# A change to a kernel

A Trainium2 kernel in raw Bass. Each change is traced through the code before it is run; then its result is given, and at the end why.

## The inputs

From the reference program:

~~~python
kernel_name = 'mk_decoder_preln_d1_seqx_r2_2d5325'
~~~

The reference program's inputs, by name, type and shape:

~~~text
x: float32 [4, 2048, 512]
ctx_1024: float32 [4, 128, 512]
mask_BxS2_bf1: bool [4, 128]
L0_attn_qkv_w: float32 [1536, 512]
L0_attn_qkv_b: float32 [1536]
L0_attn_out_w: float32 [512, 512]
L0_attn_out_b: float32 [512]
L0_xattn_Wq: float32 [512, 512]
L0_xattn_bq: float32 [512]
L0_xattn_Wk: float32 [512, 512]
L0_xattn_bk: float32 [512]
L0_xattn_Wv: float32 [512, 512]
L0_xattn_bv: float32 [512]
L0_xattn_Wo: float32 [512, 512]
L0_xattn_bo: float32 [512]
L0_ffn_Win: float32 [512, 64]
L0_ffn_bin_: float32 [64]
L0_ffn_W1: float32 [64, 16]
L0_ffn_b1: float32 [64, 16]
L0_ffn_W2: float32 [64, 16]
L0_ffn_b2: float32 [64]
L0_ffn_Wout: float32 [64, 512]
L0_ffn_bout: float32 [512]
~~~

## The kernel

This version passes the check below. Parts that the changes do not touch are left out, as marked.

~~~python
from contextlib import ExitStack
import numpy as np
import concourse.bass as bass
from concourse import mybir
F32 = mybir.dt.float32
F32R = mybir.dt.float32r
F16 = mybir.dt.float16
U8 = mybir.dt.uint8
ALU = mybir.AluOpType
ACT = mybir.ActivationFunctionType
AX = mybir.AxisListType
P = 128
D = 512
DK = D // P
R = 4
S = 2048
H = 16
DH = D // H
C = 128
TILES = S // P
SCALE = DH ** -0.5
EPS = 1e-5
# ... lines 23 to 26 left out
M = 64
INNER = 16
PAIRS = INNER // 2
PASSES = ((0, 0), (0, 1), (1, 0))
def wait(eng, sem, count):
    if isinstance(count, int) and count <= 0:
        return
    eng.wait_ge(sem, count)
def wait_each(eng, *pairs):
    pairs = [(sem, count if isinstance(count, int) else eng.snap(count)) for sem, count in pairs]
    for sem, count in pairs:
        wait(eng, sem, count)
# ... lines 39 to 45 stand in the diff
        step(j, j % 2)
# ... lines 47 to 51 left out
def is_step(j, n):
    return isinstance(j, int) and j == n
def has(j, shift=0):
    return not isinstance(j, int) or 0 <= j + shift < TILES
STAGES = 3
TB_TURNS = [("x", 0), ("x", 1), ("x", 2), ("x", 3), ("a", 0), ("a", 1), ("a", 2), ("a", 3)]
def first_block(nc, x_in, ctx_in, mask_in, x1_dram, st_dram, w_in, b_in, scratch, keep):
    with ExitStack() as stack:
        def sb(name, shape, dt=F32):
# ... lines 61 to 67 stand in the diff
            wk = [sb0(f"wk{h}", [P, DK, D], F32R) for h in range(2)]
            ctxT = [sb0(f"ctxT{h}", [P, DK, R * C], F32R) for h in range(2)]
            ctx = sb0("ctx", [P, R, D])
# ... lines 71 to 81 left out
        qk = sb("qk", [P, 2, R, D])
        xres = [sb(f"xres{p}", [P, R, D]) for p in range(2)]
# ... lines 84 to 86 left out
        aT = [[sb(f"aT{b}_{h}", [P, DK, P], F32R) for h in range(2)] for b in range(2)]
        x = [keep["x_tile"], sb("x_tile1", [P, R, D])]
        prod_pool = sb("prod_pool", [P, 2, D])
# ... lines 90 to 100 stand in the diff
        fill = sb("fill", [P, 1])
        w_first = sb("w_first", [P, 3, D])
        wv = xT[1]
# ... lines 104 to 108 left out
        stats = sb("stats", [P, R, 6])
        mv = sb("mv", [P, R, 2])
# ... lines 111 to 114 left out
        tb = [stack.enter_context(nc.psum_tensor(f"tb{i}", [P, 512], F32)) for i in range(2)]
# ... lines 116 to 122 stand in the diff
        res_done = sem("res_done")
        xt_psum, xt_hi, xt_lo = sem("xt_psum"), sem("xt_hi"), sem("xt_lo")
        qkv_psum, qkv_sb = sem("qkv_psum"), sem("qkv_sb")
        qk_mul, qk_sum, top_done, sub_done, exp_done, tot_done, rcp_done, prob_done = (
# ... lines 127 to 131 left out
        out_psum, x1_done = sem("out_psum"), sem("x1_done")
# ... lines 133 to 135 left out
        p_hi, p_lo = sem("w_hi"), sem("w_lo")
# ... lines 137 to 143 left out
        vscale = keep["vscale"]
# ... lines 145 to 148 left out
        first = [(w_in["wv"], wv[0][:, :, :], wv[1][:, :, :]), (w_in["wk"], wk[0][:, :, :], wk[1][:, :, :]),
                 chunk(0), chunk(1), chunk(2), (w_in["wout"], wout[0][:, :, :], wout[1][:, :, :])]
        QKV_PIECE = (2, 3, 4)
        SLOT, USE = (0, 1, 2, 0, 1, 0), (1, 1, 1, 2, 2, 3)
# ... lines 153 to 166 stand in the diff
                    for z in range(2)], keep["wf"], stage_wf)]
# ... lines 168 to 173 left out
        def _(sp):
# ... lines 175 to 206 left out
            def step(j, p):
# ... lines 208 to 212 left out
                if has(j, 2):
                    at = rows(j + 2)
# ... lines 215 to 234 stand in the diff
                    sp.dma_start(x1_dram[:, at, :].rearrange("t p d -> p t d"),
                                 xres[1 - p][:, :, :]).then_inc(x1_out[1 - p], 16)
# ... lines 237 to 247 stand in the diff
                base = 8 * a + 4 * (t - 2)
                wait(pool, prob_done, a + 1)
                wait(pool, qkv_sb, N_QKV * (a + 1))
# ... lines 251 to 266 left out
            def step(j, p):
# ... lines 268 to 275 left out
                    pool.wait_ge(in_bout, 16)
# ... lines 277 to 282 stand in the diff
                if has(j, -2):
                    wait(pool, var1_done, j - 1)
                    nc.gpsimd.tensor_tensor(st[p][:, :, 1], vare1[:, :], half[:, :], ALU.pow).then_inc(rstd1_done, 1)
                if has(j):
                    wait(pool, ssq_done, R * (j - 1))
                    if isinstance(j, int):
                        wait(pool, x1_out[p], 16 * (j // 2))
                    else:
                        wait(pool, x1_out[p], 8 * (j - p))
                    wait_x(pool, j, p, 0)
# ... lines 293 to 298 stand in the diff
                pool.wait_ge(shift_ready, 1)
                pool.wait_ge(p_lo, 2)
                for k in range(DK):
                    last = nc.gpsimd.tensor_tensor(raw[SLOT[n]][:, k, :], raw[SLOT[n]][:, k, :], shift[:, c, :], ALU.add)
# ... lines 303 to 311 left out
        def _(pe):
# ... lines 313 to 336 left out
            def step(j, p):
# ... lines 338 to 344 left out
                def attn_T(t):
                    if not has(j, -1):
                        return
                    a = j - 1
                    if t < 2:
                        wait(pe, attn_dve, 2 * a + t + 1)
                    else:
                        wait(pe, attn_pool, 2 * a + t - 1)
                    n = TB_TURNS.index(("a", t))
                    turn_free(n)
                    transpose_row(n % 2, attn, t).then_inc(at_psum, 1)
# ... lines 356 to 364 left out
                if is_step(j, -1):
# ... lines 366 to 371 left out
                    key_products(2)
# ... lines 373 to 378 stand in the diff
                for t in range(R):
                    products(j, p, R + t)
                    xn_T(t)
                attn_T(0)
# ... lines 383 to 445 left out
        def _(act):
            def step(j, p):
                def a_hi(t):
                    if not has(j, -1):
                        return
                    a = j - 1
                    wait(act, at_psum, R * a + t + 1)
                    wait(act, out_psum, R * a + t - 1)
                    nc.scalar.activation(aT[t % 2][0][:, :, :].rearrange("p k n -> p (k n)"),
                                         tb[TB_TURNS.index(("a", t)) % 2][:, :], ACT.Copy).then_inc(at_hi, 1)
# ... lines 456 to 464 left out
                def take(g):
# ... lines 466 to 474 left out
                    dst = v[:, t, :] if c == 2 else qk[:, c, t, :]
                    nc.scalar.activation(dst, qb[g % 4][:, :], ACT.Copy,
                                         scale=SCALE if c == 0 else 1.0).then_inc(qkv_sb, 1)
                def first_hi(n):
                    act.wait_ge(in_raw[SLOT[n]], 16 * USE[n])
# ... lines 480 to 504 stand in the diff
                    b = j - 2
                    wait(act, x1_done, R * b + t + 1)
                    wait(act, var1_done, b)
                    nc.scalar.activation(unused[:, t, :], xres[p][:, t, :], ACT.Copy,
                                         accum_out=sum1[:, t:t + 1]).then_inc(sum1_done, 1)
                def x1_mean():
                    if not has(j, -2):
                        return
                    b = j - 2
                    wait(act, sum1_done, R * (b + 1))
                    if isinstance(j, int):
                        wait(act, st_out[p], 16 * (b // 2))
                    else:
                        wait(act, st_out[p], 8 * (b - p))
                    nc.scalar.activation(st[p][:, :, 0], sum1[:, :], ACT.Copy, scale=-1.0 / D).then_inc(mean1_done, 1)
                def x1_square(t):
                    if not has(j, -2):
                        return
                    b = j - 2
                    wait(act, mean1_done, b + 1)
                    nc.scalar.activation(unused[:, t, :], xres[p][:, t, :], ACT.Square, bias=st[p][:, t, 0:1],
                                         accum_out=ssq[:, t:t + 1]).then_inc(ssq_done, 1)
                def x1_variance():
                    if not has(j, -2):
                        return
                    b = j - 2
                    wait(act, ssq_done, R * (b + 1))
                    wait(act, rstd1_done, b)
                    nc.scalar.activation(vare1[:, :], ssq[:, :], ACT.Copy, scale=1.0 / D, bias=EPS).then_inc(var1_done, 1)
                if is_step(j, -1):
                    act.wait_ge(in_bkv, 32)
                    for m in range(DK):
# ... lines 537 to 542 stand in the diff
                take(1)
# ... lines 544 to 561 left out
                x1_square(0)
                x1_square(1)
                if is_step(j, 0):
# ... lines 565 to 574 stand in the diff
                x1_variance()
                if is_step(j, -1):
                    first_hi(3)
                    for r in range(R):
                        act.wait_ge(v_trans, r + 1)
                        nc.scalar.activation(vparts[:, r, 0, :], (tb + ob)[r][:, :], ACT.Copy).then_inc(v_h, 1)
                if is_step(j, 0):
                    first_hi(4)
# ... lines 583 to 593 stand in the diff
            act.dma_start(mask8[:, :], mask_in.rearrange("b c -> (b c)").rearrange("(o n) -> o n", o=1).to_broadcast([P, R * C])
# ... lines 595 to 600 stand in the diff
            def step(j, p):
# ... lines 602 to 662 left out
                def weigh_mul(t):
                    if not has(j, -1):
                        return
                    wait(dve, prob_done, a + 1)
                    wait(dve, qkv_sb, N_QKV * (a + 1))
                    wait(dve, attn_dve, 2 * a + t)
                    nc.vector.tensor_tensor(prod[:, :, :].rearrange("p s (h d) -> p (s h) d", d=DH),
                                            v[:, :, :].rearrange("p s (h d) -> p (s h) d", d=DH),
                                            bcast(prob[:, t, :, :].rearrange("p s h -> p (s h)"), DH),
                                            ALU.mult).then_inc(pv_mul, 1)
                def weigh_sum(t):
                    if not has(j, -1):
                        return
                    wait(dve, pv_mul, 2 * a + t + 1)
                    nc.vector.tensor_tensor(prod[:, 0:2, :], prod[:, 0:2, :], prod[:, 2:4, :],
                                            ALU.add).then_inc(pv_half, 1)
                    wait(dve, pv_half, 2 * a + t + 1)
                    wait(dve, at_psum, R * (a - 1) + t + 1)
                    nc.vector.tensor_tensor(attn[:, t, :], prod[:, 0, :], prod[:, 1, :],
                                            ALU.add).then_inc(attn_dve, 1)
                def a_lo(t):
                    if not has(j, -1):
                        return
                    wait(dve, at_hi, R * a + t + 1)
                    nc.vector.tensor_tensor(aT[t % 2][1][:, :, :].rearrange("p k n -> p (k n)"),
                                            tb[TB_TURNS.index(("a", t)) % 2][:, :],
                                            aT[t % 2][0][:, :, :].rearrange("p k n -> p (k n)").bitcast(F32),
                                            ALU.subtract).then_inc(at_lo, 1)
# ... lines 691 to 699 left out
                def take_x1(t):
                    if not has(j, -1):
                        return
                    wait(dve, out_psum, R * a + t + 1)
# ... lines 704 to 723 stand in the diff
                                            ALU.subtract).then_inc(p_lo, 1)
                if is_step(j, -1):
# ... lines 726 to 731 left out
                    nc.vector.tensor_tensor(shift[:, :, :], shift[:, :, :], w_first[:, :, :], ALU.subtract).then_inc(shift_ready, 1)
                    stats_of(0, 1)
# ... lines 734 to 739 stand in the diff
                    first_lo(1)
# ... lines 741 to 752 left out
                if is_step(j, -1):
                    first_lo(2)
                    value_scale(3)
# ... lines 756 to 763 stand in the diff
                    first_lo(4)
                if is_step(j, -1):
# ... lines 766 to 774 left out
                a_lo(2)
                take_x1(1)
                score_sum(3)
                a_lo(3)
# ... lines 779 to 791 stand in the diff
                nc.vector.tensor_scalar(mask[:, :], mask8[:, :], -1.0, 1.0, ALU.mult, ALU.add).then_inc(mask_inv, 1)
                dve.wait_ge(mask_inv, 1)
                nc.vector.tensor_scalar(maskfill[:, :], mask[:, :], fill[:, 0:1], None, ALU.mult).then_inc(mask_rows, 1)
# ... lines 795 to 843 left out
TURNS = [turn for t in range(R) for turn in slot_turns(t)]
TURNS_OVER = {
    "pv": lambda j, i: 4 * j + i,
    "aT": lambda j, i: 4 * j + i - 1,
# ... lines 848 to 855 stand in the diff
# ... lines 856 to 867 left out
# ... lines 868 to 874 stand in the diff
# ... lines 875 to 881 left out
    step, kind, i = RING[at]
    return kind, TURNS_OVER[kind](step, i)
def cross_block(nc, x1_dram, st_dram, scratch, w_in, b_in, out, keep):
    with ExitStack() as stack:
        def sb(name, shape, dt=F32):
            return stack.enter_context(nc.sbuf_tensor(name, shape, dt))
        def sem(name):
# ... lines 889 to 897 stand in the diff
        ones = sb("ones", [P, P], F32R)
        kt = sb("kt", [P, 2, DK, C], F32R)
# ... lines 900 to 910 stand in the diff
# ... lines 911 to 923 left out
        ring = [stack.enter_context(nc.psum_tensor(f"ring{i}", [P, 512], F32)) for i in range(4)]
        psum = {k: sem(f"psum_{k}") for k in TURNS_OVER}
        taken = {k: sem(f"taken_{k}") for k in TURNS_OVER}
        hi = {k: sem(f"hi_{k}") for k in ("xT", "x2T", "aT", "pT", "q")}
        in_small = sem("in_small")
        consts, k_zero = sem("c_consts"), sem("k_zero")
        x1_in = keep["x1_in"]
        k_in, v_in = sem("k_in"), [sem("v_in0"), sem("v_in1")]
        xm_done, xn_done, res_done = (sem(f"c_{n}") for n in ("xm", "xn", "res"))
# ... lines 933 to 937 left out
# ... lines 938 to 944 stand in the diff
        block = stack.enter_context(nc.Block())
        @block.sync
        def _(sp):
            def load_ctx(j, p):
                row = j // 4
                rows = [row * P]
                rows = rows if isinstance(j, int) else [sp.snap(first) for first in rows]
                wait_each(sp, (scored, 16 * j), (psum["pv"], 4 * (j - 1)))
                sp.dma_start(kt[:, :, :, :].bitcast(F32), k_flat[bass.ds(rows[0], P), :, :, :]).then_inc(k_in, 16)
                sp.dma_start(fill[:, :].bitcast(F32), mask_flat[bass.ds(rows[0], P), :]).then_inc(k_in, 16)
                sp.dma_start(v[:, p, :, :], v_flat[bass.ds(rows[0], P), :, :]).then_inc(v_in[p], 16)
# ... lines 956 to 964 left out
            def store(j, p, t):
                at = tokens((j - 2) * (R * P) + t * P, P)
# ... lines 967 to 975 stand in the diff
                    store(j - 1, 1 - p, 3)
                for t in range(R - 1):
                    if active(j, "out", t):
# ... lines 979 to 984 stand in the diff
# ... lines 985 to 987 left out
# ... lines 988 to 1005 stand in the diff
                    over = TURNS_OVER["x2T"](j, t)
                    pp, tt = tile_at(t, 3, j % 2)
                    at = xn2[:, over % 2, :]
                    wait(pool, var2_done, over)
# ... lines 1010 to 1012 left out
                    else:
                        wait(pool, psum["x2T"], over - 2)
                        nc.gpsimd.tensor_tensor(at, x2[pp][:, tt, :], mv2[:, 0:1].to_broadcast([P, D]),
                                                ALU.subtract).then_inc(x2m_done, 1)
                        wait(pool, x2m_done, over)
# ... lines 1018 to 1023 stand in the diff
# ... lines 1024 to 1042 left out
        def _(pe):
# ... lines 1044 to 1057 left out
            def step(j, p):
                def scores(t):
                    if not has(j):
# ... lines 1061 to 1067 stand in the diff
                    for i in range(4):
                        part = slice(DH * i, DH * (i + 1))
                        nc.tensor.matmul(sc[i][:, :], ones[part, :],
                                         fill[part, :].rearrange("p (o c) -> p o c", o=1).to_broadcast([DH, 4, C]),
# ... lines 1072 to 1090 left out
                def attn_T(t, j=j):
                    if not active(j, "aT", t):
                        return
                    wait(pe, taken["pv"], TURNS_OVER["aT"](j, t))
                    transpose_tile(bank(j, ("aT", t)), attn).then_inc(psum["aT"], 1)
# ... lines 1096 to 1106 left out
                def out_proj(t, j=j):
                    if not active(j, "wo", t):
                        return
                    wait(pe, taken["aT"], TURNS_OVER["wo"](j, t))
                    dst = bank(j, ("wo", t))
                    product(dst[:, :], [([aT[0][:, k, :], aT[1][:, k, :]], [wo[0][:, k, :], wo[1][:, k, :]])
                                        for k in range(DK)]).then_inc(psum["wo"], 1)
# ... lines 1114 to 1120 stand in the diff
                        return
                    over = TURNS_OVER["pv"](j, t)
                    pp = (j - (t == 0)) % 2
                    wait(pe, taken["pT"], 4 * over)
# ... lines 1125 to 1138 left out
                def ffn_in(n):
# ... lines 1140 to 1149 left out
                    product(sc[number][:, cols], [([win[0][:, k, :], win[1][:, k, :]],
                                                   [x2T[0][:, k, cols], x2T[1][:, k, cols]])
                                                  for k in range(DK)]).then_inc(psum["s"], 1)
                def queries(m):
# ... lines 1154 to 1160 stand in the diff
                                        for k in range(DK)]).then_inc(psum["q"], 1)
# ... lines 1162 to 1225 left out
        def _(act):
# ... lines 1227 to 1229 left out
            def step(j, p):
# ... lines 1231 to 1266 left out
                def attn_hi(t, j=j):
                    if not active(j, "aT", t):
                        return
                    wait(act, psum["wo"], TURNS_OVER["wo"](j, t) - 1)
                    take_hi(j, "aT", t, aT[0][:, :, :])
                def norm_hi(i):
# ... lines 1273 to 1279 stand in the diff
                        return
                    if t == 3:
                        wait(act, psum["s"], j)
                    tok = slice((t + 1) % 4 * P, ((t + 1) % 4 + 1) * P)
# ... lines 1284 to 1329 left out
                prob_hi(j, 13)
# ... lines 1331 to 1337 stand in the diff
                for m in range(DK):
# ... lines 1339 to 1341 left out
                    if m == 3:
# ... lines 1343 to 1350 stand in the diff
            def take_lo(j, kind, i, dst, hi_part):
                wait(dve, hi[kind], TURNS_OVER[kind](j, i))
                src = ring[bank_of(j, (kind, i))][:, :]
                nc.vector.tensor_tensor(dst, src, hi_part, ALU.subtract).then_inc(taken[kind], 1)
            def step(j, p):
# ... lines 1356 to 1425 left out
                    nc.vector.tensor_tensor(x2[pw][:, tw, :], ring[bank_of(j, ("wo", t))][:, :], xr[pw][:, tw, :],
                                            ALU.add).then_inc(taken["wo"], 1)
# ... lines 1428 to 1523 left out
                prob_lo(j, 13)
# ... lines 1525 to 1531 stand in the diff
                                                   in1=hinge[:, 1, :], op0=ALU.mult, op1=ALU.add).then_inc(hinge_ready, 1)
# ... lines 1533 to 1545 left out
def build_program(nc, x, ctx, mask, w, b, out, debug_x1=None):
    x1_dram = debug_x1 if debug_x1 is not None else nc.dram_tensor("x1_scratch", [R, S, D], F32).ap()
    st_dram = nc.dram_tensor("st_scratch", [R, S, 2], F32).ap()
    scratch = {"k": nc.dram_tensor("k_scratch", [R, P, 2, DK, C], F32).ap(),
               "v": nc.dram_tensor("v_scratch", [R, C, 2, D], F16).ap(),
               "mask": nc.dram_tensor("mask_scratch", [R, P, C], F32).ap()}
    with ExitStack() as stack:
        def sb(name, shape, dt=F32):
            return stack.enter_context(nc.sbuf_tensor(name, shape, dt))
# ... lines 1555 to 1570 stand in the diff
    import concourse.bacc as bacc
# ... lines 1572 to 1574 left out
    def dram(name, array):
        arrays[name] = np.ascontiguousarray(array)
        return nc.dram_tensor(name, arrays[name].shape, mybir.dt.from_np(arrays[name].dtype),
# ... lines 1578 to 1593 left out
    ctx = dram("in_ctx", given["ctx_1024"])
    mask = dram("in_mask", given["mask_BxS2_bf1"].view(np.uint8))
# ... lines 1596 to 1598 left out
~~~

## The check

Each version is built for the chip and then run in the instruction-level simulator with its race detector on. The run must end, and the outputs must be finite and agree with the reference within bounds. A version can fail by a data race, a semaphore race, a deadlock, NaN or inf, wrong values, a read of memory that it has not written, or a refusal by the build. The simulator fills memory that was never written with NaN and refuses most reads of bytes that still belong to an earlier tile.

## Change 1, to the kernel above

~~~diff
--- before.py
+++ after.py
@@ -39,7 +39,7 @@
 def bcast(ap, n):
     return ap.rearrange("p (a b) -> p a b", b=1).to_broadcast([ap.shape[0], ap.shape[1], n])
 def run_steps(eng, step, last=TILES - 1):
-    for j in range(-1, last + 1):
+    for j in range(last + 1):
         step(j, j % 2)
 def run_self_steps(eng, step):
     for j in (-1, 0, 1, 2):
@@ -61,7 +61,14 @@
             return stack.enter_context(nc.sbuf_tensor(name, shape, dt))
         def sem(name):
             return stack.enter_context(nc.semaphore(name))
-        ident, wqkv, bout = keep["ident"], keep["wqkv"], keep["bout"]
+        ident, wqkv = keep["ident"], keep["wqkv"]
+        with ExitStack() as early:
+            stage_w = [early.enter_context(nc.sbuf_tensor(f"stage_w{h}", [P, DK, D], F32)) for h in range(2)]
+        with ExitStack() as early:
+            q_first = [early.enter_context(nc.sbuf_tensor(f"q_first{h}", [P, DK, R * P], F32R)) for h in range(2)]
+        keep["q"] = q_first
+        xT = [[sb(f"xT0_{h}", [P, DK, R * P], F32R) for h in range(2)]]
+        bout = sb("bout", [P, D])
         with ExitStack() as early:
             def sb0(name, shape, dt=F32):
                 return early.enter_context(nc.sbuf_tensor(name, shape, dt))
@@ -90,11 +97,11 @@
         wout = [None, sb("wout1", [P, DK, D], F32R)]
         wout[0] = sb("wout0", [P, DK, D], F32R)
         xn = sb("xn", [P, R, D])
-        xT = [[sb(f"xT{p}_{h}", [P, DK, R * P], F32R) for h in range(2)] for p in range(2)]
+        xT.append([sb(f"xT1_{h}", [P, DK, R * P], F32R) for h in range(2)])
         with ExitStack() as early:
             raw = [early.enter_context(nc.sbuf_tensor("raw0", [P, DK, D], F32)), raw1, raw2]
         unused = sb("unused", [P, DK, D])
-        st = [sb(f"st{p}", [P, R, 2]) for p in range(2)]
+        st = keep["st_self"]
         sum1, ssq, vare1 = sb("sum1", [P, R]), sb("ssq", [P, R]), sb("vare1", [P, R])
         bkv = sb("bkv", [P, 2, DK])
         rvs = sb("rvs", [P, DK])
@@ -116,7 +123,7 @@
         qb = [stack.enter_context(nc.psum_tensor(f"qb{i}", [P, 512], F32)) for i in range(4)]
         ob = [stack.enter_context(nc.psum_tensor(f"ob{i}", [P, 512], F32)) for i in range(2)]
         x_in_sem = [keep["x_in"], sem("x_in1")]
-        x1_out = [sem(f"x1_out{p}") for p in range(2)]
+        x1_out = keep["x1_out"]
         consts, fill_set = sem("consts"), sem("fill_set")
         bn_done, mv_done, var_done, rstd_done, nmr_done, xn_done = (
             sem("bn_done"), sem("mv_done"), sem("var_done"), sem("rstd_done"), sem("nmr_done"), sem("xn_done"))
@@ -153,14 +160,17 @@
         FREED = (0, 0, 0, 1, 2, 4)
         sum1_done, mean1_done, ssq_done, var1_done, rstd1_done = (
             sem("sum1_done"), sem("mean1_done"), sem("ssq_done"), sem("var1_done"), sem("rstd1_done"))
-        st_out = [sem(f"st_out{p}") for p in range(2)]
+        st_out = keep["st_out"]
+        in_bq, last_stats = sem("in_bq"), sem("last_stats")
+        x0m_done, x0n_done, x0_psum, x0_hi, x0_lo = (sem(f"x0_{n}") for n in ("m", "n", "psum", "hi", "lo"))
+        q0_psum, q0_hi, q0_lo = sem("q0_psum"), sem("q0_hi"), sem("q0_lo")
         N_QKV = 3 * R
         in_w = [sem(f"in_w{i}") for i in range(4)]
         w_hi, w_lo = sem("cw_hi"), sem("cw_lo")
         blocks = "(k p) n -> p k n"
         stage_win, stage_wf = xn[:, :, 0:2 * M], xn[:, :, 2 * M:2 * M + P]
-        pieces = [([(qk[:, 0, :, :], w_in["wq"].rearrange(blocks, p=P))], keep["wq"], qk[:, 0, :, :]),
-                  ([(qk[:, 1, :, :], w_in["wo"].rearrange(blocks, p=P))], keep["wo"], qk[:, 1, :, :]),
+        pieces = [([(stage_w[0][:, :, :], w_in["wq"].rearrange(blocks, p=P))], keep["wq"], stage_w[0]),
+                  ([(stage_w[1][:, :, :], w_in["wo"].rearrange(blocks, p=P))], keep["wo"], stage_w[1]),
                   ([(stage_win[:, :, M * z:M * z + M], w_in["win"].rearrange(blocks, p=P)) for z in range(2)],
                    keep["win"], stage_win),
                   ([(stage_wf[M * z:M * z + M, :, :], w_in["wf"].rearrange("m (k n) -> m k n", k=DK))
@@ -215,20 +225,23 @@
                     wait_each(sp, (xn_done, R * (j + 1)), (res_done, j + 1))
                     sp.dma_start(x[p][:, :, :],
                                  x_in[:, at, :].rearrange("t p d -> p t d")).then_inc(x_in_sem[p], 16)
-                if is_step(j, TILES):
-                    sp.wait_ge(qk_sum, R * TILES)
+                if is_step(j, TILES - 1):
+                    sp.wait_ge(qkv_psum, N_QKV * (TILES - 1))
                     sp.wait_ge(xt_psum, R * TILES)
-                    for n, (loads, _, _) in enumerate(pieces):
-                        for dst, part in loads:
-                            sp.dma_start(dst, part).then_inc(in_w[n], 16)
+                    for n in (0, 1):
+                        sp.dma_start(*pieces[n][0][0]).then_inc(in_w[n], 16)
+                    sp.wait_ge(xn_done, R * (TILES - 1))
                     sp.wait_ge(res_done, TILES - 1)
                     for q in range(2):
-                        sp.wait_ge(x1_out[q], 16 * ((TILES - 2) // 2))
-                        sp.wait_ge(st_out[q], 16 * ((TILES - 2) // 2))
+                        sp.wait_ge(x1_out[q], 16 * (R // 2))
+                        sp.wait_ge(st_out[q], 16 * (R // 2))
                     sp.dma_start(x[0][:, :, :],
                                  x1_dram[0, 0:R * P, :].rearrange("(t p) d -> p t d", p=P)).then_inc(keep["x1_in"], 16)
                     sp.dma_start(keep["st"][:, :, :],
                                  st_dram[0, 0:R * P, :].rearrange("(t p) c -> p t c", p=P)).then_inc(keep["x1_in"], 16)
+                    for n in (2, 3):
+                        for dst, part in pieces[n][0]:
+                            sp.dma_start(dst, part).then_inc(in_w[n], 16)
                 if has(j, -1):
                     at = rows(j - 1)
                     wait(sp, x1_done, R * j)
@@ -237,11 +250,10 @@
                 if has(j, -2):
                     at = rows(j - 2)
                     wait(sp, rstd1_done, j - 1)
+                    if is_step(j, TILES + 1):
+                        sp.wait_ge(mean1_done, TILES)
                     sp.dma_start(st_dram[:, at, :].rearrange("t p c -> p t c"), st[p][:, :, :]).then_inc(st_out[p], 16)
             run_self_steps(sp, step)
-            for p in range(2):
-                sp.wait_ge(x1_out[p], 16 * (TILES // 2))
-                sp.wait_ge(st_out[p], 16 * (TILES // 2))
         @block.gpsimd
         def _(pool):
             def weigh(a, t):
@@ -277,6 +289,8 @@
                 if is_step(j, 1):
                     pool.wait_ge(m_out, 16)
                     pool.wait_ge(k_out, 16 * 2 * R)
+                if is_step(j, TILES):
+                    first_norm()
                 if has(j, -1):
                     weigh(j - 1, 2)
                     weigh(j - 1, 3)
@@ -293,6 +307,16 @@
                     for t in range(R):
                         last = nc.gpsimd.tensor_tensor(xres[p][:, t, :], x[p][:, t, :], bout[:, :], ALU.add)
                     last.then_inc(res_done, 1)
+            def first_norm():
+                pool.wait_ge(keep["x1_in"], 32)
+                pool.wait_ge(res_done, TILES)
+                pool.wait_ge(xn_done, R * TILES)
+                for i in range(R):
+                    nc.gpsimd.tensor_tensor(x[1][:, i, :], x[0][:, i, :], keep["st"][:, i, 0:1].to_broadcast([P, D]),
+                                            ALU.add).then_inc(x0m_done, 1)
+                    pool.wait_ge(x0m_done, i + 1)
+                    nc.gpsimd.tensor_tensor(x[1][:, i, :], x[1][:, i, :], keep["st"][:, i, 1:2].to_broadcast([P, D]),
+                                            ALU.mult).then_inc(x0n_done, 1)
             def shift_weights(c):
                 n = QKV_PIECE[c]
                 pool.wait_ge(in_raw[SLOT[n]], 16 * USE[n])
@@ -373,6 +397,36 @@
                     xn_T(3)
                     key_products(3)
                     value_back()
+                    return
+                def first_norm_T(i):
+                    pe.wait_ge(x0n_done, i + 1)
+                    pe.wait_ge(qkv_sb, N_QKV * (TILES - 1) + 2 * R + i + 1)
+                    for k in range(DK):
+                        last = nc.tensor.transpose(qb[i][:, k * P:(k + 1) * P], x[1][:, i, k * P:(k + 1) * P], ident[:, :])
+                    last.then_inc(x0_psum, 1)
+                def first_queries(m):
+                    pe.wait_ge(x0_lo, R)
+                    pe.wait_ge(w_lo, 1)
+                    ms = slice(m * P, (m + 1) * P)
+                    n = 0
+                    for k in range(DK):
+                        for a, b in PASSES:
+                            last = nc.tensor.matmul(qb[m][:, :], keep["wq"][a][:, k, ms], xT[1][b][:, k, :],
+                                                    start=(n == 0), stop=(n == 11))
+                            n += 1
+                    last.then_inc(q0_psum, 1)
+                if is_step(j, TILES):
+                    for i in range(R):
+                        first_norm_T(i)
+                    first_queries(0)
+                    first_queries(1)
+                    first_queries(2)
+                    attn_T(0)
+                    first_queries(3)
+                    output_projection(j, 0)
+                    for t in range(1, R):
+                        attn_T(t)
+                        output_projection(j, t)
                     return
                 for g in range(4):
                     products(j, p, g)
@@ -480,25 +534,30 @@
                     if n in QKV_PIECE:
                         act.wait_ge(w_fixed, QKV_PIECE.index(n) + 1)
                     nc.scalar.activation(first[n][1], raw[SLOT[n]][:, :, :], ACT.Copy).then_inc(p_hi, 1)
-                def split_hi(n):
-                    if not is_step(j, TILES):
-                        return
+                def split_hi(n, k=None):
                     loads, (whi, _), staging = pieces[n]
                     act.wait_ge(in_w[n], 16 * len(loads))
-                    act.wait_ge(qkv_psum, N_QKV * TILES)
-                    for k in range(DK):
-                        if n == 1:
-                            last = nc.scalar.activation(whi[:, k, :], staging[:, k, :], ACT.Copy,
-                                                        scale=keep["vscale"][:, k:k + 1])
-                        elif k == 0:
-                            last = nc.scalar.activation(whi, staging, ACT.Copy)
-                    last.then_inc(w_hi, 1)
+                    act.wait_ge(qkv_psum, N_QKV * (TILES - 1) + R * min(n + 1, 3))
+                    if n == 1:
+                        nc.scalar.activation(whi[:, k, :], staging[:, k, :], ACT.Copy,
+                                             scale=keep["vscale"][:, k:k + 1]).then_inc(w_hi, 1)
+                    else:
+                        nc.scalar.activation(whi, staging[:, :, :], ACT.Copy).then_inc(w_hi, 1)
                 if is_step(j, -1):
                     for k in range(DK):
                         act.wait_ge(trans, k + 1)
                         nc.scalar.activation(ctxT[0][:, k, :], qb[k][:, :], ACT.Copy).then_inc(t_hi, 1)
                     first_hi(0)
                     first_hi(1)
+                def first_norm_hi(i):
+                    act.wait_ge(x0_psum, i + 1)
+                    nc.scalar.activation(xT[1][0][:, :, i * P:(i + 1) * P], qb[i][:, :], ACT.Copy).then_inc(x0_hi, 1)
+                def first_queries_hi(m):
+                    act.wait_ge(in_bq, 16)
+                    act.wait_ge(q0_psum, m + 1)
+                    act.wait_ge(w_lo, 1 + DK)
+                    nc.scalar.activation(q_first[0][:, m, :], qb[m][:, :], ACT.Identity,
+                                         bias=keep["bq"][:, m:m + 1]).then_inc(q0_hi, 1)
                 def x1_sum(t):
                     if not has(j, -2):
                         return
@@ -537,6 +596,31 @@
                         act.wait_ge(v_prod, m + 1)
                         nc.scalar.activation(vT[:, m, :], qb[m][:, :], ACT.Identity, bias=bkv[:, 1, m:m + 1]
                                              ).then_inc(v_sb, 1)
+                if is_step(j, TILES):
+                    x1_sum(0)
+                    x1_sum(1)
+                    x1_sum(2)
+                    for i in range(R):
+                        first_norm_hi(i)
+                    x1_sum(3)
+                    x1_mean()
+                    x1_square(0)
+                    x1_square(1)
+                    first_queries_hi(0)
+                    x1_square(2)
+                    x1_square(3)
+                    x1_variance()
+                    first_queries_hi(1)
+                    split_hi(2)
+                    first_queries_hi(2)
+                    a_hi(0)
+                    split_hi(3)
+                    first_queries_hi(3)
+                    for t in range(1, R):
+                        a_hi(t)
+                    return
+                if is_step(j, TILES + 1):
+                    return
                 take(0)
                 x1_sum(0)
                 x1_sum(1)
@@ -565,10 +649,10 @@
                     for m in range(DK):
                         act.wait_ge(k_masked, m + 1)
                         nc.scalar.activation(khi[:, m, :], kT[:, m, :], ACT.Copy).then_inc(k_hi, 1)
-                split_hi(0)
-                split_hi(1)
                 for t in range(R):
                     take(R + t)
+                    if is_step(j, TILES - 1) and t == 2:
+                        split_hi(0)
                     x_hi(t)
                     if t < 2:
                         x1_square(t + 2)
@@ -583,11 +667,11 @@
                     first_hi(5)
                 if is_step(j, 1):
                     act.wait_ge(v_out, 16 * 2 * R)
-                split_hi(2)
-                split_hi(3)
                 for t in range(R):
                     a_hi(t)
                     take(2 * R + t)
+                    if is_step(j, TILES - 1):
+                        split_hi(1, t)
                 if has(j):
                     wait(act, sub_done, j + 1)
                     nc.scalar.activation(prob[:, :, :, :], prob[:, :, :, :], ACT.Exp).then_inc(exp_done, 1)
@@ -595,6 +679,7 @@
                           ).then_inc(in_mask, 16)
             for i, name in enumerate(("bk", "bv")):
                 act.dma_start(bkv[:, i, :], b_in[name]).then_inc(in_bkv, 16)
+            act.dma_start(keep["bq"][:, :], b_in["bq"]).then_inc(in_bq, 16)
             run_self_steps(act, step)
         @block.vector
         def _(dve):
@@ -704,20 +789,39 @@
                     wait(dve, res_done, a + 1)
                     nc.vector.tensor_tensor(xres[1 - p][:, t, :], ob[t % 2][:, :], xres[1 - p][:, t, :],
                                             ALU.add).then_inc(x1_done, 1)
-                def split_lo(n):
-                    if not is_step(j, TILES):
-                        return
+                def split_lo(n, k=None):
                     _, (whi, wlo), staging = pieces[n]
-                    dve.wait_ge(w_hi, n + 1)
-                    for k in range(DK):
-                        if n == 1:
-                            last = nc.vector.scalar_tensor_tensor(out=wlo[:, k, :], in0=staging[:, k, :],
-                                                                  scalar=keep["vscale"][:, k:k + 1],
-                                                                  in1=whi[:, k, :].bitcast(F32),
-                                                                  op0=ALU.mult, op1=ALU.subtract)
-                        elif k == 0:
-                            last = nc.vector.tensor_tensor(wlo, staging, whi.bitcast(F32), ALU.subtract)
-                    last.then_inc(w_lo, 1)
+                    if n == 1:
+                        dve.wait_ge(w_hi, 1 + k + 1)
+                        nc.vector.scalar_tensor_tensor(out=wlo[:, k, :], in0=staging[:, k, :],
+                                                       scalar=keep["vscale"][:, k:k + 1],
+                                                       in1=whi[:, k, :].bitcast(F32),
+                                                       op0=ALU.mult, op1=ALU.subtract).then_inc(w_lo, 1)
+                    else:
+                        dve.wait_ge(w_hi, 1 if n == 0 else DK + n)
+                        nc.vector.tensor_tensor(wlo, staging[:, :, :], whi.bitcast(F32), ALU.subtract).then_inc(w_lo, 1)
+                def first_norm_lo(i):
+                    dve.wait_ge(x0_hi, i + 1)
+                    tok = slice(i * P, (i + 1) * P)
+                    nc.vector.tensor_tensor(xT[1][1][:, :, tok], qb[i][:, :].rearrange("p (k n) -> p k n", n=P),
+                                            xT[1][0][:, :, tok].bitcast(F32), ALU.subtract).then_inc(x0_lo, 1)
+                def first_queries_lo(m):
+                    dve.wait_ge(q0_hi, m + 1)
+                    nc.vector.scalar_tensor_tensor(out=q_first[1][:, m, :], in0=qb[m][:, :], scalar=keep["bq"][:, m:m + 1],
+                                                   in1=q_first[0][:, m, :].bitcast(F32),
+                                                   op0=ALU.add, op1=ALU.subtract).then_inc(q0_lo, 1)
+                def last_stats_of(t):
+                    dve.wait_ge(x1_done, R * a + t + 1)
+                    dve.wait_ge(var_done, TILES)
+                    nc.vector.bn_stats(stats[:, t, :], xres[1 - p][:, t, :]).then_inc(last_stats, 1)
+                    dve.wait_ge(last_stats, 2 * t + 1)
+                    nc.vector.bn_aggr(mv[:, t, :], stats[:, t, :]).then_inc(last_stats, 1)
+                def last_variance():
+                    dve.wait_ge(last_stats, 2 * R)
+                    dve.wait_ge(st_out[1 - p], 16 * (TILES // 2 - 1))
+                    nc.vector.tensor_scalar(st[1 - p][:, :, 0], mv[:, :, 0], -1.0, None, ALU.mult).then_inc(mean1_done, 1)
+                    dve.wait_ge(rstd1_done, TILES - 1)
+                    nc.vector.tensor_scalar(vare1[:, :], mv[:, :, 1], EPS, None, ALU.add).then_inc(var1_done, 1)
                 def first_lo(n):
                     dve.wait_ge(p_hi, n + 1)
                     nc.vector.tensor_tensor(first[n][2], raw[SLOT[n]][:, :, :], first[n][1].bitcast(F32),
@@ -734,6 +838,36 @@
                     variance_of(0)
                 if is_step(j, 1):
                     dve.wait_ge(k_out, 16 * 2 * R)
+                if is_step(j, TILES):
+                    softmax_norm()
+                    for i in range(R):
+                        first_norm_lo(i)
+                    weigh_mul(0)
+                    weigh_sum(0)
+                    first_queries_lo(0)
+                    weigh_mul(1)
+                    a_lo(0)
+                    weigh_sum(1)
+                    first_queries_lo(1)
+                    first_queries_lo(2)
+                    take_x1(0)
+                    last_stats_of(0)
+                    a_lo(1)
+                    first_queries_lo(3)
+                    split_lo(2)
+                    split_lo(3)
+                    take_x1(1)
+                    a_lo(2)
+                    last_stats_of(1)
+                    take_x1(2)
+                    a_lo(3)
+                    last_stats_of(2)
+                    take_x1(3)
+                    last_stats_of(3)
+                    last_variance()
+                    return
+                if is_step(j, TILES + 1):
+                    return
                 softmax_norm()
                 shift_mean()
                 if is_step(j, -1):
@@ -756,8 +890,8 @@
                 score_mul(1)
                 x_lo(2)
                 score_sum(1)
-                split_lo(0)
-                split_lo(1)
+                if is_step(j, TILES - 1):
+                    split_lo(0)
                 x_lo(3)
                 if is_step(j, 0):
                     keys_lo()
@@ -779,13 +913,14 @@
                 softmax_top()
                 if is_step(j, 0):
                     first_lo(5)
-                split_lo(2)
-                split_lo(3)
                 if has(j, 2):
                     stats_of(j + 2, 2)
                 take_x1(2)
                 if has(j, 2):
                     variance_of(j + 2)
+                if is_step(j, TILES - 1):
+                    for k in range(DK):
+                        split_lo(1, k)
                 take_x1(3)
             def mask_tiles():
                 dve.wait_ge(in_mask, 16)
@@ -848,8 +983,8 @@
     "wo": lambda j, i: 4 * j + i - 1,
     "x2T": lambda j, i: 4 * j + i - 2,
     "pT": lambda j, i: 16 * j + i + 1,
-    "xT": lambda j, i: 4 * (j + 1) + i + 1,
-    "q": lambda j, i: 4 * (j + 1) + i + 1,
+    "xT": lambda j, i: 4 * j + i + 1,
+    "q": lambda j, i: 4 * j + i + 1,
     "s": lambda j, i: j,
     "out": lambda j, i: 4 * (j - 2) + i + 1,
 }
@@ -868,7 +1003,7 @@
 ENDING = [(END, "pT", 14), (END, "pT", 15), (TILES, "aT", 0), (END, "x2T", 3), (TILES, "pv", 0), (TILES, "wo", 0),
           (TILES, "aT", 1), (TILES, "x2T", 0), (TILES, "wo", 1), (TILES, "x2T", 1), (TILES, "x2T", 2)]
 ENDING += [(j, "out", i) for j in (TILES, TILES + 1) for i in range(R)]
-RING = [(j, kind, i) for j in range(-1, TILES) for kind, i in TURNS
+RING = [(j, kind, i) for j in range(TILES) for kind, i in TURNS
         if active(j, kind, i) and (j, kind, i) not in ENDING] + ENDING
 PLACE = {turn: n for n, turn in enumerate(RING)}
 def bank_of(j, turn):
@@ -889,9 +1024,14 @@
             return stack.enter_context(nc.semaphore(name))
         ident, vscale = keep["ident"], keep["vscale"]
         wq, wo, win, wf = keep["wq"], keep["wo"], keep["win"], keep["wf"]
+        q = keep["q"]
+        for h in range(2):
+            sb(f"q_place{h}", [P, DK, 4 * P])
         bo = sb("bo", [P, D])
+        xr = [sb(f"xr{p}", [P, R, D]) for p in range(2)]
+        x2 = [sb(f"x2_{p}", [P, R, D]) for p in range(2)]
         bf = sb("bf", [P, D])
-        bq = sb("bq", [P, DK])
+        bq = keep["bq"]
         bin_ = sb("bin", [P, 1])
         hinge = sb("hinge", [P, 3, PAIRS])
         b2 = sb("b2", [P, 1])
@@ -900,11 +1040,8 @@
         fill = sb("fillrows", [P, C], F32R)
         v = sb("v_c", [C, 2, 2, D], F16)
         x1, st = keep["x_tile"], keep["st"]
-        xr = [sb(f"xr{p}", [P, R, D]) for p in range(2)]
-        x2 = [sb(f"x2_{p}", [P, R, D]) for p in range(2)]
         xn = sb("xn_c", [P, R, D])
         xT = [sb(f"xT_c{h}", [P, DK, 4 * P], F32R) for h in range(2)]
-        q = [sb(f"q{h}", [P, DK, 4 * P], F32R) for h in range(2)]
         prob = sb("prob_c", [P, H, C])
         pT = [sb(f"pT{h}", [C, H, P], F16) for h in range(2)]
         attn = sb("attn_c", [P, D])
@@ -938,7 +1075,7 @@
         stored = [[sem(f"stored{p}_{t}") for t in range(R)] for p in range(2)]
         small = [(bo[:, :], b_in["bo"].rearrange("(o n) -> o n", o=1).to_broadcast([P, D])),
                  (bf[:, :], b_in["bf"].rearrange("(o n) -> o n", o=1).to_broadcast([P, D])),
-                 (bq[:, :], b_in["bq"]), (bin_[0:M, :], b_in["bin"]), (bin_[M:2 * M, :], b_in["bin"]),
+                 (bin_[0:M, :], b_in["bin"]), (bin_[M:2 * M, :], b_in["bin"]),
                  (b2[0:M, :], b_in["b2"])]
         small += [(hinge[M * z:M * z + M, n, :], b_in[name][z]) for n, name in enumerate(("w1", "b1", "w2"))
                   for z in range(2)]
@@ -967,9 +1104,10 @@
                 wait(sp, taken["out"], TURNS_OVER["out"](j, t))
                 sp.dma_start(out_flat[at, :], x2[p][:, t, :]).then_inc(stored[p][t], 16)
             def step(j, p):
-                if has(j, 1) and not is_step(j, -1):
+                if has(j, 1):
                     at = tokens((j + 1) * (R * P), R * P)
-                    wait_each(sp, (xn_done, R * (j + 1)), (res_done, R * (j + 1)))
+                    wait(sp, xn_done, R * j)
+                    wait(sp, res_done, R * (j + 1))
                     sp.dma_start(x1[:, :, :], x1_flat[at, :].rearrange("(t p) d -> p t d", p=P)).then_inc(x1_in, 16)
                     sp.dma_start(st[:, :, :], st_flat[at, :].rearrange("(t p) c -> p t c", p=P)).then_inc(x1_in, 16)
                 if active(j - 1, "out", 3):
@@ -979,6 +1117,12 @@
                         store(j, p, t)
                 if has(j, 1):
                     load_ctx(j + 1, 1 - p)
+            load_ctx(0, 0)
+            for p in range(2):
+                sp.wait_ge(keep["x1_out"][p], 16 * (TILES // 2))
+                sp.wait_ge(keep["st_out"][p], 16 * (TILES // 2))
+            for dst, part in small:
+                sp.dma_start(dst, part).then_inc(in_small, 16)
             run_steps(sp, step, TILES + 1)
             store(TILES + 1, 1, 3)
             for p in range(2):
@@ -988,18 +1132,16 @@
         def _(pool):
             def step(j, p):
                 def norm(i):
-                    over = 4 * (j + 1) + i + 1
+                    over = 4 * j + i + 1
                     wait(pool, psum["xT"], over - 4)
                     nc.gpsimd.tensor_tensor(xn[:, i, :], x1[:, i, :], st[:, i, 0:1].to_broadcast([P, D]),
                                             ALU.add).then_inc(xm_done, 1)
                     wait(pool, xm_done, over)
                     nc.gpsimd.tensor_tensor(xn[:, i, :], xn[:, i, :], st[:, i, 1:2].to_broadcast([P, D]),
                                             ALU.mult).then_inc(xn_done, 1)
-                def residual(i):
-                    if is_step(j, -1) and i == 0:
-                        pool.wait_ge(in_small, 16 * len(small))
+                def residual(i, j=j):
                     wait(pool, taken["wo"], 4 * (j - 1) + i + 1)
-                    nc.gpsimd.tensor_tensor(xr[1 - p][:, i, :], x1[:, i, :], bo[:, :], ALU.add).then_inc(res_done, 1)
+                    nc.gpsimd.tensor_tensor(xr[(j + 1) % 2][:, i, :], x1[:, i, :], bo[:, :], ALU.add).then_inc(res_done, 1)
                 def norm2(j, t):
                     if not active(j, "x2T", t):
                         return
@@ -1018,6 +1160,10 @@
                         wait(pool, rstd2_done, over)
                         nc.gpsimd.tensor_tensor(at, at, rstd2[:, 0:1].to_broadcast([P, D]), ALU.mult).then_inc(xn2_done, 1)
                     nc.gpsimd.tensor_tensor(x2[pp][:, tt, :], x2[pp][:, tt, :], bf[:, :], ALU.add).then_inc(bf_added, 1)
+                if is_step(j, 0):
+                    pool.wait_ge(in_small, 16 * len(small))
+                    for i in range(R):
+                        residual(i, -1)
                 if has(j, 1):
                     wait(pool, x1_in, 32 * (j + 2))
                     norm(0)
@@ -1061,7 +1207,7 @@
                         return
                     cols = slice(t * P, (t + 1) * P)
                     if t == 0:
-                        wait(pe, taken["q"], 4 * (j + 1))
+                        wait(pe, taken["q"], 4 * j)
                         wait(pe, k_in, 32 * (j + 1))
                         wait(pe, relu_done, PAIRS * (j - 1))
                     wait(pe, exped, 16 * j + 4 * t)
@@ -1114,7 +1260,7 @@
                 def norm_T(i):
                     if not has(j, 1):
                         return
-                    wait(pe, xn_done, 4 * (j + 1) + i + 1)
+                    wait(pe, xn_done, 4 * j + i + 1)
                     transpose_tile(bank(j, ("xT", i)), xn[:, i, :]).then_inc(psum["xT"], 1)
                 def values(t, j=j):
                     if not active(j, "pv", t):
@@ -1154,7 +1300,7 @@
                     if not has(j, 1):
                         return
                     if m == 0:
-                        wait(pe, taken["xT"], 4 * (j + 2))
+                        wait(pe, taken["xT"], 4 * (j + 1))
                     dst = bank(j, ("q", m))
                     ms = slice(m * P, (m + 1) * P)
                     product(dst[:, :], [([wq[0][:, k, ms], wq[1][:, k, ms]], [xT[0][:, k, :], xT[1][:, k, :]])
@@ -1273,7 +1419,7 @@
                     if not has(j, 1):
                         return
                     if i == 0:
-                        wait(act, psum["q"], 4 * (j + 1))
+                        wait(act, psum["q"], 4 * j)
                     take_hi(j, "xT", i, xT[0][:, :, i * P:(i + 1) * P])
                 def norm2_hi(t, j=j):
                     if not active(j, "x2T", t):
@@ -1331,7 +1477,7 @@
                 if is_step(j, TILES - 1):
                     ending()
                     return
-                if is_step(j, -1):
+                if is_step(j, 0):
                     act.wait_ge(in_small, 16 * len(small))
                 if has(j, 1):
                     wait(act, scored, 16 * (j + 1))
@@ -1343,8 +1489,6 @@
                         gate_hi()
                     if has(j, 1):
                         take_hi(j, "q", m, q[0][:, m, :], ACT.Identity, bias=bq[:, m:m + 1])
-            for dst, src in small:
-                act.dma_start(dst, src).then_inc(in_small, 16)
             run_steps(act, step)
         @block.vector
         def _(dve):
@@ -1525,7 +1669,7 @@
                 if is_step(j, TILES - 1):
                     ending()
                     return
-                if is_step(j, -1):
+                if is_step(j, 0):
                     dve.wait_ge(in_small, 16 * len(small))
                     dve.wait_ge(consts, 1)
                     nc.vector.scalar_tensor_tensor(out=hinge[:, 1, :], in0=hinge[:, 0, :], scalar=bin_[:, 0:1],
@@ -1555,16 +1699,16 @@
         keep = {"ident": sb("ident", [P, P]), "vscale": sb("vscale", [P, DK])}
         keep["x_tile"] = sb("x_tile0", [P, R, D])
         keep["st"] = sb("st_c", [P, R, 2])
+        keep["st_self"] = [sb(f"st{p}", [P, R, 2]) for p in range(2)]
+        keep["bq"] = sb("bq", [P, DK])
+        for name in ("x1_out", "st_out"):
+            keep[name] = [stack.enter_context(nc.semaphore(f"{name}{p}")) for p in range(2)]
         keep["x_in"] = stack.enter_context(nc.semaphore("x_in0"))
         keep["x1_in"] = stack.enter_context(nc.semaphore("x1_in"))
         keep["wqkv"] = [sb(f"wqkv{h}", [P, DK, 3 * D], F32R) for h in range(2)]
         for name, first, width in (("wq", 0, D), ("wo", D, D), ("win", 2 * D, 2 * M), ("wf", 2 * D + 2 * M, P)):
             keep[name] = [part[:, :, first:first + width] for part in keep["wqkv"]]
-        with ExitStack() as stack1:
-            def sb1(name, shape, dt=F32):
-                return stack1.enter_context(nc.sbuf_tensor(name, shape, dt))
-            keep["bout"] = sb1("bout", [P, D])
-            first_block(nc, x, ctx, mask, x1_dram, st_dram, w, b, scratch, keep)
+        first_block(nc, x, ctx, mask, x1_dram, st_dram, w, b, scratch, keep)
         if debug_x1 is None:
             cross_block(nc, x1_dram, st_dram, scratch, w, b, out, keep)
 def kernel(**inputs):
~~~

### Trace

1. Hunks in order.
- `run_steps` starts at 0.
- `first_block` allocations: `stage_w` and `q_first` in freed `early` stacks, then `xT0_*`, then `bout`.
- `xT1_*` appended; `st`, `x1_out`, `st_out` taken from `keep`; new semaphores `in_bq`, `last_stats`, `x0*`, `q0*`.
- `pieces` 0 and 1 stage in `stage_w`.
- SP: loads move to j=15; `mean1_done` wait at j=17; final waits removed.
- Pool `first_norm`; PE `first_norm_T`, `first_queries` into `qb`.
- ACT and DVE: `split_hi`/`split_lo` per k, own step 16, empty step 17, `last_stats_of`.
- Cross block: `xT` and `q` counts drop by 4, `RING` from 0, `q_place`, `xr`/`x2` moved, `small` loads to SP, `residual(i, -1)`.
- `build_program`: `keep` entries, `bout` stack removed.

2. Aliasing. `stage_w` is 2 × 4·512·4 B = 16 KiB. `q_first` and `xT0_*` have the same size and start, so all three name the same bytes. In the cross block `q_place0/1` come first and reserve those bytes for `q`. `bo` lands on `bout`, and `xr`/`x2` on what follows. Lines 61-95 are partly left out, so the space total cannot be formed; the reordering adds nothing large.

3. Does the `stage_w` load overwrite `xT[0]` in use? Tile 14 is the last even tile. SP waits `qkv_psum >= 12·15 = 180`, all products of tiles 0..14. Their `x_lo` reads of `xT[0][0]` precede those products. Tile 15 uses `xT[1]`. Closed, with `products` itself left out.

4. `q_first` writes over `stage_w`. `first_queries_hi` waits `w_lo >= 5`. DVE issues `split_lo(0)` and four `split_lo(1,k)` at j=15, giving `w_lo` 1..5, each behind `w_hi` 1..5. All staging reads are done. `first_queries_lo(m)` follows through `q0_hi`.

5. `w_hi` numbering: `split_hi(0)` 1, `split_hi(1,0..3)` 2..5, piece 2 is 6, piece 3 is 7. The waits are 1, `k+2`, and `DK+n` = 6, 7. They match.

6. `split_hi` writes into `wqkv`. Piece 0 waits 180+4 = 184, piece 1 waits 188, pieces 2 and 3 wait 192. PE issues `products` g=0..3, `R+t`, then presumably `2R+t`. `take(2R+t)` and the wait `qkv_sb >= 180+8+i+1` agree with the order q, k, v by groups of four. The mapping from g to c is left out. Under that order columns 0..511 are free at 184 and 512..1023 at 188.

7. SP at j=15. `has(15,2)` is false. The `xt_psum >= 64` wait: `xn_T` runs one tile ahead (it appears at j=-1), so 64 is reached in PE step 14. The earlier code waited for it at j=16. `xn` is then free for `stage_win`/`stage_wf`.
The overwrite of `x[0]` (tile 14) waits `xn_done >= 60` and `res_done >= 15`, covering tiles 0..14. Its `bn_stats` reads precede the normalisation.
The load reads `x1_dram[0, 0:512]`, rows written by tiles 0..3: two stores per parity, 32 = `16·(R//2)`. Is 32 ambiguous? The third store on `x1_out[0]` is tile 4. Pool waited `x1_out[0] >= 32` at j=4 before writing `xres[0]`, and that store follows via `x1_done`. For `st_out`, `x1_mean` with b=4 waits 32 likewise. The value is a clean point on both.

8. Deadlock at SP j=15? `res_done >= 15` comes from Pool step 14, which waits `x1_out[0] >= 112` (tile 12, stored at SP j=13). `qkv_psum 180` is PE step 14. The store of tile 14 is issued after these, and Pool step 15 needs only `x1_out[1] >= 112` (tile 13, SP j=14). ACT `split_hi(0)` needs `in_w[0]`, issued first. No cycle.

9. Pool `first_norm` at j=16 writes `x[1]` after `res_done >= 16` and `xn_done >= 64`, and reads `x[0]` and `keep["st"]` after `x1_in >= 32`. `st[...,0]` holds the negated mean, so the add matches cross `norm`. None of these waits depends on step 16 work, so `weigh(15,2)` and `weigh(15,3)` follow.

10. PSUM `qb[i]`. The transposes wait `qkv_sb >= 189+i`, the last take from bank `(8+i)%4 = i`. ACT reads after `x0_psum`, DVE after `x0_hi`, so they never overlap. `first_queries` waits `x0_lo >= 4`, all four banks drained, and opens with `start=(n == 0)`; 4·3 = 12 matmuls. `xT[1]` is overwritten after `x0_psum >= 1`, which implies `qkv_sb >= 189`. Is product g=11 finished? `first_norm_hi(0)` writes token columns 0..127 only, which products of t=0 read (g=0, 4, 8); `first_norm_hi(i)` pairs with g=8+i through its own wait. Ordered, taking t = g%4 from `qb[g % 4]` and `products(j, p, R + t)`.

11. Cycle test at step 16. PE: norm_T, Q0-2, `attn_T(0)`, Q3, projections. DVE before `weigh_sum(0)` needs `x0_hi`, which ACT gives after `x1_sum(0..2)` (`x1_done` 57..59, from DVE step 15). `first_queries_lo(0)` needs ACT past `x1_square(1)`, which needs no later DVE work. `a_lo(0)` needs `a_hi(0)`, which ACT reaches after `x1_variance` (`rstd1_done >= 14`, Pool step 15), `first_queries_hi(1)`, `split_hi(2)` (`in_w[2]`, 32) and `first_queries_hi(2)`; none needs later DVE work. `attn_T(1)` frees its turn from step 15 or 16 work already issued. `split_lo(3)` needs `w_hi` 7, before `a_hi(1)`. No loop closes; `turn_free` is left out.

12. Last statistics, a=15, p=0. `xres[1]` read after `x1_done >= 61+t`. `stats`/`mv` rewritten after `var_done >= 16`; other readers of `mv` for tile 15 ran at step 14 or before, ordered through the normalisation, products and `x1_done` chain. `st[1]` waits `st_out[1] >= 112` (tile 13). `mean1_done` 15 comes from ACT's `x1_mean` b=14; is DVE's increment ordered after it? `x1_mean` precedes `x1_square` and `first_queries_hi`, whose `q0_hi` DVE waited on. `vare1` waits `rstd1_done >= 15`, after `var1_done` 15. Pool j=17 waits `var1_done >= 16`; SP waits `rstd1_done >= 16` and `mean1_done >= 16`.

13. Removed final waits. The last stores read `xres[1]` and `st[1]`. `st` now lives in `keep`. The `small` loads, `residual` (after `in_small`) and all step loads come after SP's waits for 128. `load_ctx(0, 0)` precedes them and writes `kt`, `fill`, `v`. These start after 16 + 2 + 32 KiB plus `bf` and `ones`; `xr`/`x2` were moved ahead to lie over `qk` and `xres`, whose addresses depend on lines left out. Early writes of `ones` and zero fills lie in the same later range.

14. Cross counts. j=0 `norm` waits `x1_in >= 64`: 32 from the first block plus tile 1. SP's overwrite of `x1` waits `res_done >= 4` from `residual(i,-1)`, and `xn_done >= 4j`. `scores` at j=0 waits `taken["q"] >= 0`; `q` tile 0 came from the first block. `q` tile 1 is written after `scored >= 16`. With the ring starting at 0, `4j+i+1` counts fit. `small` still loads `bin`; `bq` was loaded under `in_bq`.

15. No printed line yields a certain fault. The riskiest new accesses are `q_first` over `stage_w`, closed by `act.wait_ge(w_lo, 1 + DK)`, and cross-block writes near the in-flight store of `xres[1]`, held by the SP waits before `small`. A residual chance of a race remains there. The version is expected to pass.

Verdict before the run: it passes the check (chance of passing: 66 in 100).

### Result

The version passed the check. It also gave the right result on a Trainium2 chip.

## Why change 1 passed

A near version read memory that it had not written, or went out of bounds:

~~~text
RuntimeError: Attempt to read data for sbuf tensor q0 (id: 73) accessed memory that's potentially conflicting with
  - q_first0 (line 68, 
~~~

From that version to this one:

~~~diff
--- before.py
+++ after.py
@@ -67,4 +67,5 @@
         with ExitStack() as early:
             q_first = [early.enter_context(nc.sbuf_tensor(f"q_first{h}", [P, DK, R * P], F32R)) for h in range(2)]
+        keep["q"] = q_first
         xT = [[sb(f"xT0_{h}", [P, DK, R * P], F32R) for h in range(2)]]
         bout = sb("bout", [P, D])
@@ -1024,5 +1025,7 @@
         ident, vscale = keep["ident"], keep["vscale"]
         wq, wo, win, wf = keep["wq"], keep["wo"], keep["win"], keep["wf"]
-        q = [sb(f"q{h}", [P, DK, 4 * P], F32R) for h in range(2)]
+        q = keep["q"]
+        for h in range(2):
+            sb(f"q_place{h}", [P, DK, 4 * P])
         bo = sb("bo", [P, D])
         xr = [sb(f"xr{p}", [P, R, D]) for p in range(2)]
~~~

The new risk is the first query tile: `first_queries_hi` and `first_queries_lo` write it in `first_block`, and the cross block reads it at step 0, where `wait(pe, taken["q"], 4 * j)` asks for nothing.

In the near version `q = [sb(f"q{h}", ...)]` came first in `cross_block`, so `q0` lay on the bytes of `q_first0`, yet nothing had written them under the name `q0`. The message names that pair: a read of `q0` conflicting with `q_first0`. The deciding rule is the simulator's, seen in the message: most reads of bytes that still belong to an earlier tile are refused.

Here `keep["q"] = q_first` and `q = keep["q"]` make writer and reader the same tensor. `q_first` was freed when its `early` stack closed, so the two `q_place` tensors (4·512·4 B = 8 KiB each) occupy those 16 KiB and keep `bo` and `xr` off them; dropping them is not run.

Inside the first block the same bytes also carry `xT0_*` and `stage_w`. `sp.wait_ge(qkv_psum, N_QKV * (TILES - 1))` (180) precedes the staging loads, and `act.wait_ge(w_lo, 1 + DK)` (5) precedes the `q_first` writes. The simulator and the chip run both passed. Whether the near version would be wrong on a chip is not run.

The trace in hindsight. Step 2 came nearest the deciding place: it placed `q_place0/1` over `q_first`, and step 14 noted that tile 0 of `q` comes from the first block. Neither said that reading under the name `q_first` is what the simulator requires, and step 15 ranked other accesses as riskier. Counts recomputed hold: 180, 184/188/192, `w_hi` 1..7, 189+i, 112, 128. Steps 3, 6, 7, 10, 11 and 13 rested on left-out lines (`products`, `take`, `xn_T`, `turn_free`, allocation order). The pass settles, for the simulator, the g-to-column order in step 6 and the step 13 doubt about `load_ctx(0, 0)` against the `xres[1]` store.

To carry over. When a change moves the first write of a buffer into an earlier block, check that the later block reads it through the same tensor handle, not a new tensor at the same address, and that a freed allocation is held by a placeholder of equal size and position.
